# A change to a kernel

A Trainium2 kernel in raw Bass. Each change is traced through the code before it is run; then its result is given, and at the end why.

## The inputs

The reference program's inputs, by name, type and shape:

~~~text
x: float32 [8, 256, 256]
ctx_1024: float32 [8, 256, 256]
g_xattn: float32 [1]
g_ffn: float32 [1]
L0_xattn_Wq: float32 [256, 256]
L0_xattn_Wk: float32 [256, 256]
L0_xattn_Wv: float32 [256, 256]
L0_ffn_Wg: float32 [8, 256]
L0_ffn_W1: float32 [8, 512, 256]
L0_ffn_b1: float32 [8, 512]
L0_ffn_A1: float32 [8, 16, 256]
L0_ffn_B1: float32 [8, 512, 16]
L0_ffn_W2: float32 [8, 256, 512]
L0_ffn_b2: float32 [8, 256]
L0_ffn_A2: float32 [8, 16, 512]
L0_ffn_B2: float32 [8, 256, 16]
L0_ffn_W3: float32 [8, 512, 256]
L0_ffn_b3: float32 [8, 512]
L0_ffn_A3: float32 [8, 16, 256]
L0_ffn_B3: float32 [8, 512, 16]
~~~

## The kernel

This version passes the check below. Parts that the changes do not touch are left out, as marked.

~~~python
from contextlib import ExitStack
import numpy as np
import concourse.bass as bass
from concourse import mybir
F32 = mybir.dt.float32
F32R = mybir.dt.float32r
BF16 = mybir.dt.bfloat16
I32 = mybir.dt.int32
U32 = mybir.dt.uint32
ALU = mybir.AluOpType
ACT = mybir.ActivationFunctionType
AX = mybir.AxisListType.X
P = 128
B, S, D = 8, 256, 256
E, HID, R, K = 8, 512, 16, 2
TOK = B * S
NJ = TOK // P
CH = D // P
HC = HID // P
TPB = S // P
NT_SLOTS = TOK * K // P + E - 1
XBUF = 4
KJ = K * NJ
EPS = 1e-5
GAMMA = 0.96875
KINDS = 3
WCOL = CH * HID
UNITS = 2 * KINDS
UC = WCOL // 2
LCOL = D + HID
LROWS = 3 * R
KEPT = 5
NSTAGE = 6
BCOL = 2 * HID + D
C_TRI, C_IOTA, C_SEG = 0, P, 2 * P
C_HI = 3 * P
C_TILE = C_HI + KJ
C_E = C_TILE + NT_SLOTS
C_P = C_E + E
C_PAD = C_P + 1
C_END = C_PAD + 1
def flamingo(nc, x, ctxT, wqkv, tables, mask, gates_in, w_all, lora, biases, wgT, ident_in, consts, out):
    xn2_d = nc.dram_tensor("xn2_rows", (TOK, D + K), F32, kind="Internal").ap()
    out_rows = out.rearrange("b s d -> (b s) d")
    lora_d = nc.dram_tensor("lora_parts", (E - KEPT, LROWS, KINDS * LCOL), F32, kind="Internal").ap()
    lora_rows = lora_d.rearrange("e (r a) c -> (e r) a c", a=3)
    whole = ExitStack()
    with whole:
        def sb(stack, name, shape, dt=F32):
            return stack.enter_context(nc.sbuf_tensor(name, shape, dt))
        def sem(name):
            return whole.enter_context(nc.semaphore(name))
        bank = [whole.enter_context(nc.psum_tensor(f"bank{i}", [P, 512], F32)) for i in range(8)]
        WH = sb(whole, "WH", [P, E * KINDS * WCOL], F32R)
        WL = sb(whole, "WL", [P, E * KINDS * WCOL], BF16)
        ident = sb(whole, "ident", [P, P])
# ... lines 57 to 80 left out
        LS = [sb(early, f"LS{i}", [P, LCOL], F32R) for i in range(2)]
# ... lines 82 to 91 left out
        BB = sb(whole, "BB", [P, E, BCOL])
# ... lines 93 to 99 left out
        OH = sb(route, "OH", [P, K, E, NJ], BF16); H = sb(route, "H", [P, E, NJ], BF16)
        CNT = sb(route, "CNT", [P, E, NJ]); INC = sb(route, "INC", [P, E, NJ])
# ... lines 102 to 104 left out
        Z = sb(route, "Z", [P, E, NJ]); PO = sb(route, "PO", [P, E, NJ])
        PK = sb(route, "PK", [P, K, E, NJ]); pos = sb(route, "pos", [P, K, NJ])
# ... lines 107 to 109 left out
        AT = sb(route, "AT", [P, KJ, 3, NT_SLOTS], BF16)
        BS = [sb(route, f"BS{i}", [P, KJ // 4, P], BF16) for i in range(2)]
        SV = sb(route, "SV", [P, 3, NT_SLOTS]); val = sb(route, "val", [P, NT_SLOTS])
        gof = sb(route, "gof", [P, NT_SLOTS]); nh = sb(route, "nh", [P, NT_SLOTS])
        ET = sb(route, "ET", [1, NT_SLOTS, E]); ef = sb(route, "ef", [1, NT_SLOTS])
# ... lines 115 to 119 left out
        xh = [sb(tiles, f"xh{p}", [P, D], F32R) for p in range(2)]
        xl = [sb(tiles, f"xl{p}", [P, D], F32R) for p in range(2)]
        xb = [sb(tiles, f"xb{p}", [P, D], BF16) for p in range(2)]
        h1 = sb(tiles, "h1", [P, HID])
        g = sb(tiles, "g", [P, HID])
        gh = sb(tiles, "gh", [P, HID], F32R); gl = sb(tiles, "gl", [P, HID], F32R)
        gb = sb(tiles, "gb", [P, HID], BF16)
# ... lines 127 to 153 left out
        s_h1b, s_h3b, s_b2g = sem("s_h1b"), sem("s_h3b"), sem("s_b2g")
# ... lines 155 to 160 left out
        s_h1, s_h3, s_silu, s_g = sem("s_h1"), sem("s_h3"), sem("s_silu"), sem("s_g")
        s_gT, s_gh, s_gl, s_gb = sem("s_gT"), sem("s_gh"), sem("s_gl"), sem("s_gb")
        s_y, s_ys = sem("s_y"), sem("s_ys")
# ... lines 164 to 168 left out
        def batch_steps(step):
            for s in range(B + 2):
                step(s, s % 2, s < B, 1 <= s <= B, s >= 2)
        def tile_steps(engine, step):
            for i in range(NT_SLOTS):
                step(i, i % XBUF, i == 0, i + 1 < NT_SLOTS)
        def half(s, u):
            return (s - u) // 2
        def pos_wait(eng, sm, val):
            if not isinstance(val, int) or val > 0:
                eng.wait_ge(sm, val)
        def settle(eng):
            eng.sem_inc(s_waited, 1)
# ... lines 182 to 189 left out
        def _(sp):
            def load_x(t, u):
                pos_wait(sp, s_x2, t - 1)
                settle(sp)
                sp.dma_start(xs[u][:], x[t]).then_inc(s_xload[u], 16)
            def load_ctx(t, u):
                pos_wait(sp, s_vproj, t - 1)
                settle(sp)
                sp.dma_start(cx[u][:], ctxT[t]).then_inc(s_ctx[u], 16)
            def load_factors(s, u, kind):
                lb = (u * KINDS + kind) % 2
                pos_wait(sp, s_unit, 2 * (s * KINDS + kind) - 2)
                cols = slice(kind * LCOL, (kind + 1) * LCOL)
                if s == 0 and kind < 2:
                    sp.wait_ge(s_lzero, kind + 1)
                if s >= KEPT:
                    if s == KEPT and kind == 0:
# ... lines 207 to 209 left out
                for part in range(3):
                    if s == 0 and kind == 0:
                        if part == 0:
                            sp.wait_ge(s_lhi, 1)
                        else:
                            sp.wait_ge(s_lround, part)
                            sp.wait_ge(s_lrest[part - 1], KINDS)
                    sp.dma_start(LS[lb][part * R:(part + 1) * R, :].bitcast(F32), lpart[part][s * R:(s + 1) * R, cols].bitcast(F32)
                                 ).then_inc(s_ls[lb], 16)
            def load_weights(s, u, kind):
                for m in (2 * kind, 2 * kind + 1):
                    pos_wait(sp, s_wl, s * UNITS + m - NSTAGE + 1)
                    b = (u * UNITS + m) % NSTAGE
                    sp.dma_start(stage[b][:], w_all[s, m]).then_inc(s_stage[b], 16)
            def load_units(s, u, kind):
                load_factors(s, u, kind)
                if s > 0:
                    load_weights(s, u, kind)
# ... lines 228 to 230 left out
            sp.dma_start(tab[:, 2:4], tables[:, 2:4]).then_inc(s_ktab, 16)
            sp.dma_start(ident[:], ident_in).then_inc(s_vtab, 16)
            sp.dma_start(wq[:, 2], wqkv[:, 2]).then_inc(s_vtab, 16)
            sp.dma_start(lraw, lora).then_inc(s_lraw, 16)
# ... lines 235 to 237 left out
            sp.dma_start(wg[:], wgT).then_inc(s_tab, 16)
            def turn(t, u, more=True, units=True):
                if units:
                    load_units(t - 2, u, 0)
                if more:
                    load_ctx(t, u)
                if units:
                    load_units(t - 2, u, 1)
                    load_units(t - 2, u, 2)
                if more:
                    load_x(t, u)
# ... lines 249 to 256 left out
            sp.wait_ge(s_store, 32 * B)
            sp.wait_ge(s_wl, E * UNITS)
            sp.wait_ge(s_L, B)
            for e in range(E):
                sp.dma_start(BB[:, e, :], biases[e:e + 1, :].to_broadcast([P, BCOL])).then_inc(s_bb, 16)
                if e == 0:
                    sp.wait_ge(s_gates, 1)
# ... lines 264 to 268 left out
        def _(pe):
            def keep_clock(n, src):
                for _ in range(n):
                    nc.tensor.matmul(pW[0][:, :], src[:, 0:P], src[:, 0:512], start=True, stop=True)
# ... lines 273 to 275 left out
            def unit(s, u, m):
                kind, n = m // 2, s * UNITS + m
                i, lb = s * KINDS + kind, (u * KINDS + kind) % 2
                if m % 2 == 0:
                    pe.wait_ge(s_ls[lb], 3 * 16 * ((i - lb) // 2 + 1))
                pos_wait(pe, s_add, n - 1)
                L = LS[lb]
                if kind < 2:
# ... lines 284 to 290 left out
                last.then_inc(s_unit, 1)
            def transposes(src, sig):
                for t in range(TPB):
                    for c in range(CH):
                        last = nc.tensor.transpose(pT[:, c * S + t * P:c * S + (t + 1) * P], src[:, t, c * P:(c + 1) * P],
                                                   ident[:])
                last.then_inc(sig, 1)
            def step(s, u, one, two, three):
                def units(*ms):
                    if two:
                        for m in ms:
                            unit(s - 1, 1 - u, m)
                if one:
                    pe.wait_ge(s_ctx[u], 16 * (half(s, u) + 1))
                    pos_wait(pe, s_krot, s)
                    for m in range(2):
                        for c in range(CH):
# ... lines 308 to 316 left out
                if two:
                    pe.wait_ge(s_kT, 2 * s)
                    pe.wait_ge(s_qT, 2 * s)
                    for kb in range(TPB):
                        o, n = kb * S, S - kb * P
                        for m in range(2):
                            last = nc.tensor.matmul(pS[:, o:o + n], kT[:, m, kb * P:(kb + 1) * P], qT[:, m, kb * P:S],
                                                    start=(m == 0), stop=(m == 1))
                    last.then_inc(s_scores, 1)
                units(0, 1)
                if three:
                    pe.wait_ge(s_xn2T, s - 1)
                    pe.wait_ge(s_qrot, min(s, B))
                    pos_wait(pe, s_L, s - 2)
                    for t in range(TPB):
                        for c in range(CH):
                            last = nc.tensor.matmul(pL[:, t * E:(t + 1) * E], xn2T[:, c, t * P:(t + 1) * P], wg[:, c, :],
                                                    start=(c == 0), stop=(c == CH - 1))
                    last.then_inc(s_logit, 1)
                if two:
                    vv = v[1 - u]
                    pe.wait_ge(s_ret, s)
                    pe.wait_ge(s_v, s)
                    pos_wait(pe, s_x2, s - 1)
                    nc.tensor.matmul(pO[:, 0:D], ret[:, 0:P], vv[:, 0, :], start=True, stop=True)
                    nc.tensor.matmul(pO[:, D:2 * D], ret[:, P:2 * P], vv[:, 0, :], start=True, stop=False)
                    nc.tensor.matmul(pO[:, D:2 * D], ret[:, 2 * P:3 * P], vv[:, 1, :], start=False, stop=True
                                     ).then_inc(s_out, 1)
                if one:
# ... lines 346 to 352 left out
                if one:
                    if not two:
                        pe.wait_ge(s_tab, 4 * 16)
                    pe.wait_ge(s_xnT, s + 1)
                    pos_wait(pe, s_qrot, s)
                    pos_wait(pe, s_L, s - 1)
                    for m in range(2):
                        for c in range(CH):
                            last = nc.tensor.matmul(pQ[:, m * S:(m + 1) * S], wq[:, 0, c, m * P:(m + 1) * P], xnT[:, c, :],
                                                    start=(c == 0), stop=(c == CH - 1))
                    last.then_inc(s_qproj, 1)
                    pos_wait(pe, s_v, s)
                    for t in range(TPB):
                        for c in range(CH):
                            last = nc.tensor.matmul(pV[:, t * D:(t + 1) * D], cx[u][:, c, t * P:(t + 1) * P], wq[:, 2, c, :],
                                                    start=(c == 0), stop=(c == CH - 1))
                    last.then_inc(s_vproj, 1)
                    units(4, 5)
            batch_steps(step)
            Hf = H[:].rearrange("p e j -> p (e j)")
            pe.wait_ge(s_H, 1)
            nc.tensor.matmul(pK[:, 0:P], tri[:], Hf, start=True, stop=True)
            nc.tensor.matmul(pQ[:, 0:P], ones[:], Hf, start=True, stop=True).then_inc(s_rank, 1)
            keep_clock(16, WL)
            q = KJ // 4
            for kj in range(KJ):
                if kj % q == 0:
                    pe.wait_ge(s_bs, kj // q + 1)
                    pe.wait_ge(s_atj, kj // q + 1)
                    pe.wait_ge(s_atp, kj // q + 1)
                last = nc.tensor.matmul(pV[:, 0:3 * NT_SLOTS], BS[kj // q % 2][:, kj % q, :],
                                        AT[:, kj].rearrange("p a i -> p (a i)"), start=(kj == 0), stop=(kj == KJ - 1))
                if kj % q == q - 1:
                    last.then_inc(s_slots, 1)
                    keep_clock(4, WL)
            keep_clock(22, WL)
            pX, pH1, pH3, pG, pY = bank[0], bank[1], bank[2], bank[3], bank[4]
            def x_transposes(i, q):
                pe.wait_ge(s_xg[q], 16 * ((i - q) // XBUF + 1))
                if i > 0:
                    pe.wait_ge(s_xh, i)
                    pe.wait_ge(s_xb, i)
                    pe.wait_ge(s_xl, i)
                for c in range(CH):
                    last = nc.tensor.transpose(pX[:, c * P:(c + 1) * P], xg[q][:, c * P:(c + 1) * P], ident[:])
                last.then_inc(s_xT, 1)
            def up(dst, i, p, e, kind, sig):
                pos_wait(pe, s_h1b if kind == 0 else s_h3b, i)
                for part, (lhs, W, ready) in enumerate(((xh, WH, s_xh), (xl, WH, s_xl), (xb, WL, s_xb))):
                    if kind == 0:
                        pe.wait_ge(ready, i + 1)
                    for c in range(CH):
                        last = nc.tensor.matmul(dst[:, :], lhs[p][:, c * P:(c + 1) * P],
                                                W[:, bass.ds(e * (UNITS * UC) + (2 * kind + c) * UC, HID)],
                                                start=(part == 0 and c == 0), stop=(part == 2 and c == CH - 1))
                last.then_inc(sig, 1)
            def g_transposes(i):
                pe.wait_ge(s_g, i + 1)
                for c in range(HC):
                    last = nc.tensor.transpose(pG[:, c * P:(c + 1) * P], g[:, c * P:(c + 1) * P], ident[:])
                last.then_inc(s_gT, 1)
            def down(i, e):
                pos_wait(pe, s_ys, i)
                for part, (lhs, W, ready) in enumerate(((gh, WH, s_gh), (gl, WH, s_gl), (gb, WL, s_gb))):
                    pe.wait_ge(ready, i + 1)
                    for c in range(HC):
                        last = nc.tensor.matmul(pY[:, 0:D], lhs[:, c * P:(c + 1) * P],
                                                W[:, bass.ds(e * (UNITS * UC) + 4 * UC + c * D, D)],
                                                start=(part == 0 and c == 0), stop=(part == 2 and c == HC - 1))
                last.then_inc(s_y, 1)
            regs = [pe.alloc_register(f"expert{q}") for q in range(XBUF)]
            def expert(q):
                return pe.snap(regs[q], min_val=0, max_val=E - 1)
            def read_expert(i, q):
                pe.reg_load(regs[q], eid[0:1, i:i + 1])
            def tile(i, q, first, more):
                p = q % 2
                up(pH1, i, p, expert(q), 0, s_h1)
                if not first:
                    g_transposes(i - 1)
                if more:
                    x_transposes(i + 1, (q + 1) % XBUF)
                up(pH3, i, p, expert(q), 1, s_h3)
                if more:
                    read_expert(i + 1, (q + 1) % XBUF)
                if not first:
                    down(i - 1, expert((q - 1) % XBUF))
            pe.wait_ge(s_routed, 1)
            read_expert(0, 0)
            x_transposes(0, 0)
            tile_steps(pe, tile)
            g_transposes(NT_SLOTS - 1)
            down(NT_SLOTS - 1, expert((NT_SLOTS - 1) % XBUF))
        @block.scalar
        def _(act):
            act.dma_start(gin[:], gates_in).then_inc(s_gin, 16)
            act.wait_ge(s_gin, 16)
            nc.scalar.activation(tg[:], gin[:], ACT.Tanh).then_inc(s_tg, 1)
            act.wait_ge(s_eps, 1)
            def store_factors(part):
                act.wait_ge(s_lhi, 1)
                if part > 0:
                    act.wait_ge(s_lround, part)
                    act.wait_ge(s_lrest[part - 1], KINDS)
                act.dma_start(lora_rows[:, part, :], lpart[part][KEPT * R:E * R, :].bitcast(F32)).then_inc(s_lstore, 16)
            def round_factors():
                act.wait_ge(s_lraw, 16)
                nc.scalar.activation(lpart[0], lraw, ACT.Copy).then_inc(s_lhi, 1)
            def pair_factors():
                for part, cols in ((1, lB), (2, lA)):
                    for a, b in cols:
                        last = nc.scalar.activation(lpart[part][:, a:b], lraw[:, a:b], ACT.Copy)
                    last.then_inc(s_lround, 1)
            def weight_hi(s, u, m):
                act.wait_ge(s_add, s * UNITS + m + 1)
                nc.scalar.activation(w_dst(WH, s, m), stage[(u * UNITS + m) % NSTAGE][:], ACT.Copy).then_inc(s_wh, 1)
            def normal(src, rs, nm, dst, sig):
                for t in range(TPB):
                    last = nc.scalar.activation(dst[:, t, :], src[:, t, :], ACT.Identity, scale=rs[:, t:t + 1],
                                                bias=nm[:, t:t + 1])
                last.then_inc(sig, 1)
            def first_two(b):
                act.wait_ge(s_top, 2 * b + 2)
                nc.scalar.activation(M2[:, b * TPB:(b + 1) * TPB, :], M8[:, :, 0:K], ACT.Copy).then_inc(s_two, 1)
                nc.scalar.activation(idxf[:, :, b * TPB:(b + 1) * TPB], I8[:, :, 0:K].rearrange("p t k -> p k t"), ACT.Copy
                                     ).then_inc(s_two, 1)
            def step(s, u, one, two, three):
                hi = lambda *ms: [weight_hi(s - 1, 1 - u, m) for m in ms]
                if three:
                    act.wait_ge(s_xn2Tp, s - 1)
                    nc.scalar.activation(xn2T[:].rearrange("p c t -> p (c t)"), pT[:, :], ACT.Copy).then_inc(s_xn2T, 1)
                    if not two:
                        for m in range(4, UNITS):
                            weight_hi(E - 1, 1, m)
                if one:
                    act.wait_ge(s_mv1, s + 1)
                    nc.scalar.activation(sd1[:], mv1[:, :, 1], ACT.Sqrt, bias=eps_t[:]).then_inc(s_sd1, 1)
                    act.wait_ge(s_nm1, s + 1)
                    pos_wait(act, s_xnTp, s)
                    normal(xs[u], rs1, nm1, xn, s_xn)
                if two:
# ... lines 494 to 496 left out
                if one:
                    act.wait_ge(s_xnTp, s + 1)
                    nc.scalar.activation(xnT[:].rearrange("p c t -> p (c t)"), pT[:, :], ACT.Copy).then_inc(s_xnT, 1)
                if s == 0:
                    round_factors()
# ... lines 502 to 511 left out
                if one:
                    act.wait_ge(s_vproj, s + 1)
                    nc.scalar.activation(v[u][:].rearrange("p t d -> p (t d)"), pV[:, :], ACT.Copy).then_inc(s_v, 1)
                if two:
                    if not one:
                        hi(2, 3)
                    rows = bass.ds((s - 1) * S, S)
                    act.wait_ge(s_x2, s)
                    act.wait_ge(s_xn2, s)
# ... lines 521 to 528 left out
            nc.scalar.activation(e2[:], dl[:], ACT.Exp).then_inc(s_e2, 1)
            q = KJ // 4
            for c in range(4):
                act.wait_ge(s_ind, c + 1)
                nc.scalar.activation(AT[:, c * q:(c + 1) * q, 1, :], AT[:, c * q:(c + 1) * q, 2, :], ACT.Copy,
                                     scale=cst[:, C_P:C_P + 1]).then_inc(s_atp, 1)
            pX, pH1, pG = bank[0], bank[1], bank[3]
            def x_parts(i, p):
                act.wait_ge(s_xT, i + 1)
                pos_wait(act, s_h3, i - 1)
                nc.scalar.activation(xh[p][:], pX[:, 0:D], ACT.Copy).then_inc(s_xh, 1)
                nc.scalar.activation(xb[p][:], pX[:, 0:D], ACT.Copy).then_inc(s_xb, 1)
            def g_high(i):
                act.wait_ge(s_gT, i + 1)
                pos_wait(act, s_y, i)
                nc.scalar.activation(gh[:], pG[:, :], ACT.Copy).then_inc(s_gh, 1)
            def g_short(i):
                act.wait_ge(s_gh, i + 1)
                nc.scalar.activation(gb[:], gh[:].bitcast(F32), ACT.Copy).then_inc(s_gb, 1)
            def tile(i, q, first, more):
                p = q % 2
                if not first:
                    g_high(i - 1)
                if more:
                    x_parts(i + 1, 1 - p)
                if not first:
                    g_short(i - 1)
                act.wait_ge(s_h1b, i + 1)
                nc.scalar.activation(h1[:], h1[:], ACT.Silu).then_inc(s_silu, 1)
                e = act.value_load(eid[0:1, i:i + 1], min_val=0, max_val=E - 1)
                act.wait_ge(s_gs, i + 1)
                if i >= 2:
                    act.wait_ge(s_scat[p], 16 * half(i, p))
                nc.scalar.activation(ys[p][:], BB[:, bass.ds(e, 1), 2 * HID:BCOL].rearrange("p o d -> p (o d)"), ACT.Copy,
                                     scale=gs[q]).then_inc(s_b2g, 1)
            act.wait_ge(s_routed, 1)
            act.wait_ge(s_bb, 16 * E)
            x_parts(0, 0)
            tile_steps(act, tile)
            g_high(NT_SLOTS - 1)
            g_short(NT_SLOTS - 1)
        @block.gpsimd
        def _(pool):
            def weight_lo(s, u, m):
                pool.wait_ge(s_wh, s * UNITS + m + 1)
                nc.gpsimd.tensor_tensor(w_dst(WL, s, m), stage[(u * UNITS + m) % NSTAGE][:], w_dst(WH, s, m).bitcast(F32),
                                        ALU.subtract).then_inc(s_wl, 1)
            def rotated(dst, sig):
                nc.gpsimd.tensor_tensor(dst[:, 0, :], tA[:, 0, :], tB[:, 1, :], ALU.subtract).then_inc(sig, 1)
                nc.gpsimd.tensor_tensor(dst[:, 1, :], tA[:, 1, :], tB[:, 0, :], ALU.add).then_inc(sig, 1)
            nc.gpsimd.memset(eps_t[:], EPS).then_inc(s_eps, 1)
            for lb in range(2):
                nc.gpsimd.memset(LS[lb][:].bitcast(F32), 0.0).then_inc(s_lzero, 1)
            pool.wait_ge(s_lhi, 1)
            for a, b in lB[1:]:
                nc.gpsimd.tensor_tensor(lpart[2][:, a:b], lraw[:, a:b], lpart[0][:, a:b].bitcast(F32), ALU.subtract
                                        ).then_inc(s_lrest[1], 1)
            def step(s, u, one, two, three):
                if one:
                    pool.wait_ge(s_krot, s + 1)
                    if two:
                        pool.wait_ge(s_scores, s)
                    rotated(kT, s_kT)
                if two:
                    for m in range(4):
                        weight_lo(s - 1, 1 - u, m)
                if one:
                    pool.wait_ge(s_qrot, s + 1)
                    rotated(qT, s_qT)
                if two:
                    for m in range(4, UNITS):
                        weight_lo(s - 1, 1 - u, m)
            batch_steps(step)
            pool.wait_ge(s_store, 32 * B)
            q = KJ // 4
            for c in range(4):
                pool.wait_ge(s_ind, c + 1)
                nc.gpsimd.tensor_tensor(AT[:, c * q:(c + 1) * q, 0, :], AT[:, c * q:(c + 1) * q, 2, :],
                                        cst[:, C_HI + c * q:C_HI + (c + 1) * q].unsqueeze(2).to_broadcast([P, q, NT_SLOTS]),
                                        ALU.mult).then_inc(s_atj, 1)
            def gather(i):
                q = i % XBUF
                if i >= XBUF:
                    pool.wait_ge(s_xT, i - XBUF + 1)
                    pool.wait_ge(s_gs, i - XBUF + 1)
                nc.gpsimd.indirect_dma_start(out=xg[q][:], out_offset=None, in_=xn2_d,
                                             in_offset=bass.IndirectOffsetOnAxis(ap=gidx[:, i:i + 1], axis=0)
                                             ).then_inc(s_xg[q], 16)
            def scatter(i):
                p = i % 2
                if i >= 1:
                    pool.wait_ge(s_scat[1 - p], 16 * ((i + p) // 2))
                pool.wait_ge(s_ys, i + 1)
                nc.gpsimd.indirect_dma_start(out=out_rows, out_offset=bass.IndirectOffsetOnAxis(ap=sidx[:, i:i + 1], axis=0),
                                             in_=ys[p][:], in_offset=None, bounds_check=TOK - 1,
                                             oob_is_err=False, compute_op=ALU.add).then_inc(s_scat[p], 16)
            pool.wait_ge(s_routed, 1)
            pool.wait_ge(s_gates_d, 16)
            for i in range(XBUF - 1):
                gather(i)
            for i in range(NT_SLOTS):
                if i + XBUF - 1 < NT_SLOTS:
                    gather(i + XBUF - 1)
                if i >= 1:
                    scatter(i - 1)
            scatter(NT_SLOTS - 1)
        @block.vector
        def _(dve):
            def add(s, u, m):
                n, b = s * UNITS + m, (u * UNITS + m) % NSTAGE
                dve.wait_ge(s_unit, n + 1)
                dve.wait_ge(s_stage[b], 16 * ((n - b) // NSTAGE + 1))
                nc.vector.tensor_tensor(stage[b][:], pW[m % 2][:, :], stage[b][:], ALU.add).then_inc(s_add, 1)
            def rotate(bankt, which, row, sig=None):
                dst = (tA, tB)[row]
                t = tab[:, which + row, :].unsqueeze(1).to_broadcast([P, 2, S])
                last = nc.vector.tensor_tensor(dst[:], bankt[:, :].rearrange("p (m t) -> p m t", m=2), t, ALU.mult)
                if sig is not None:
                    last.then_inc(sig, 1)
            norms = [0]
            def sums(src, st):
                for t in range(TPB):
                    last = nc.vector.bn_stats(st[:, t, :], src[:, t, :])
                last.then_inc(s_ln, 1)
                norms[0] += 1
                return norms[0]
            def variance(st, mv, sig, n):
                dve.wait_ge(s_ln, n)
                for t in range(TPB):
                    last = nc.vector.bn_aggr(mv[:, t, :], st[:, t, :])
                last.then_inc(sig, 1)
            def scale(sd, rs):
                nc.vector.reciprocal(rs[:], sd[:]).then_inc(s_ln, 1)
                norms[0] += 1
                return norms[0]
            def shift(mv, rs, nm, sig, n):
                dve.wait_ge(s_ln, n)
                for t in range(TPB):
                    last = nc.vector.tensor_scalar(nm[:, t:t + 1], mv[:, t, 0:1], rs[:, t:t + 1], -1.0, ALU.mult, ALU.mult)
                last.then_inc(sig, 1)
            nc.vector.memset(idle_x, 0.0).then_inc(s_idle, 1)
            dve.wait_ge(s_xload[0], 16)
# ... lines 671 to 674 left out
            def factor_rests():
                dve.wait_ge(s_lhi, 1)
                for part, a, b in [(1, a, b) for a, b in lA] + [(2, *lB[0])]:
                    nc.vector.tensor_tensor(lpart[part][:, a:b], lraw[:, a:b], lpart[0][:, a:b].bitcast(F32), ALU.subtract
                                            ).then_inc(s_lrest[part - 1], 1)
            early_sums = [0]
            def step(s, u, one, two, three):
                b = s - 2
                weight = lambda m: add(s - 1, 1 - u, m)
                def row_maxima():
                    dve.wait_ge(s_logit, b + 1)
                    nc.vector.tensor_copy(L8[:], pL[:, 0:TPB * E].rearrange("p (t e) -> p t e", t=TPB)).then_inc(s_L, 1)
                def sorted_eight():
                    dve.wait_ge(s_L, b + 1)
                    pos_wait(dve, s_two, 2 * b)
                    for t in range(TPB):
                        last = nc.vector.max(M8[:, t, :], L8[:, t, :])
                    last.then_inc(s_top, 1)
                def indices():
                    dve.wait_ge(s_top, 2 * b + 1)
                    for t in range(TPB):
                        last = nc.vector.max_index(I8[:, t, :], M8[:, t, :], L8[:, t, :])
                    last.then_inc(s_top, 1)
                if one:
                    dve.wait_ge(s_kproj, s + 1)
                    pos_wait(dve, s_qT, 2 * s)
                    rotate(pK, 2, 0)
                    if s > 0:
# ... lines 703 to 710 left out
                if two:
                    dve.wait_ge(s_scores, s)
                    pos_wait(dve, s_out, s - 1)
                    nc.vector.tensor_tensor(ret[:, 0:2 * P], pS[:, 0:2 * P], msk[:], ALU.mult)
                    nc.vector.tensor_tensor(ret[:, 2 * P:3 * P], pS[:, 2 * P:3 * P], msk[:, 0:P], ALU.mult).then_inc(s_ret, 1)
                    weight(0)
                    weight(1)
# ... lines 718 to 724 left out
                if two:
                    if s == 1:
                        dve.wait_ge(s_tg, 1)
                    pos_wait(dve, s_store, 32 * (s - 1))
                    dve.wait_ge(s_out, s)
                    nc.vector.scalar_tensor_tensor(x2[:].rearrange("p t d -> p (t d)"), pO[:, :], tg[:, 0:1],
                                                   xs[1 - u][:].rearrange("p t d -> p (t d)"), ALU.mult, ALU.add
                                                   ).then_inc(s_x2, 1)
                if two:
# ... lines 734 to 740 left out
                    dve.wait_ge(s_sd2, s)
                    pos_wait(dve, s_xn2, s - 1)
                    shift(mv2, rs2, nm2, s_nm2, scale(sd2, rs2))
                    if not one:
# ... lines 745 to 753 left out
                if s + 1 < B:
                    dve.wait_ge(s_xload[1 - u], 16 * (half(s + 1, 1 - u) + 1))
                    early_sums[0] = sums(xs[1 - u], st1)
                if one and two:
                    weight(4)
                    weight(5)
            batch_steps(step)
            done = [0]
            def then(ins):
                done[0] += 1
                ins.then_inc(s_r, 1)
                dve.wait_ge(s_r, done[0])
            col = lambda c, n: cst[:, c:c + n]
            dve.wait_ge(s_two, 2 * B)
            dve.wait_ge(s_wl, E * UNITS)
            dve.wait_ge(s_store, 32 * B)
            dve.wait_ge(s_cst, 16)
            nc.vector.tensor_tensor(dl[:], M2[:, :, 1], M2[:, :, 0], ALU.subtract).then_inc(s_dl, 1)
            nc.vector.tensor_copy(tri[:], col(C_TRI, P))
            nc.vector.memset(ones[:], 1.0)
# ... lines 774 to 777 left out
            then(last)
            nc.vector.tensor_tensor(H[:], OH[:, 0], OH[:, 1], ALU.add).then_inc(s_H, 1)
            dve.wait_ge(s_e2, 1)
            then(nc.vector.tensor_scalar(den[:], e2[:], 1.0, None, ALU.add))
            then(nc.vector.reciprocal(wa[:], den[:]))
            then(nc.vector.tensor_tensor(wb[:], e2[:], wa[:], ALU.mult))
            nc.vector.tensor_scalar(gate[:, :, 0], wa[:], tg[:, 1:2], None, ALU.mult)
            nc.vector.tensor_scalar(gate[:, :, 1], wb[:], tg[:, 1:2], None, ALU.mult).then_inc(s_gates, 1)
            dve.wait_ge(s_rank, 1)
            flat = lambda t: t[:].rearrange("p e j -> p (e j)")
            then(nc.vector.tensor_copy(flat(CNT), pQ[:, 0:P]))
            then(nc.vector.tensor_tensor_scan(flat(INC), col(C_SEG, P), flat(CNT), 0.0, ALU.mult, ALU.add))
            then(nc.vector.tensor_scalar(ti[:], INC[:, :, NJ - 1], float(P - 1), None, ALU.add))
            then(nc.vector.tensor_scalar(ts[:], ti[:], 7, None, ALU.arith_shift_right))
            then(nc.vector.tensor_copy(nt[:], ts[:]))
            then(nc.vector.tensor_tensor_scan(tend[:], one8[:], nt[:], 0.0, ALU.mult, ALU.add))
            nc.vector.tensor_tensor(base[:], tend[:], nt[:], ALU.subtract)
            then(nc.vector.tensor_tensor(Z[:], INC[:], CNT[:], ALU.subtract))
            then(nc.vector.scalar_tensor_tensor(PO[:], base[:].unsqueeze(2).to_broadcast([P, E, NJ]), float(P), Z[:],
                                                ALU.mult, ALU.add))
            then(nc.vector.tensor_tensor(flat(Z), pK[:, 0:P], flat(PO), ALU.add))
            for k in range(K):
                last = nc.vector.tensor_tensor(PK[:, k], OH[:, k], Z[:], ALU.mult)
            then(last)
            then(nc.vector.reduce_sum(pos[:], PK[:].rearrange("p k e j -> p k j e"), axis=AX))
# ... lines 803 to 809 left out
            for c in range(4):
                r = slice(c * q, (c + 1) * q)
                nc.vector.tensor_tensor(AT[:, r, 2, :], col(C_TILE, NT_SLOTS).unsqueeze(1).to_broadcast([P, q, NT_SLOTS]),
                                        tlf[:, r].unsqueeze(2).to_broadcast([P, q, NT_SLOTS]), ALU.is_equal).then_inc(s_ind, 1)
                if c >= 2:
                    dve.wait_ge(s_slots, c - 1)
                nc.vector.tensor_tensor(BS[c % 2][:], col(C_IOTA, P).unsqueeze(1).to_broadcast([P, q, P]),
                                        slf[:, r].unsqueeze(2).to_broadcast([P, q, P]), ALU.is_equal).then_inc(s_bs, 1)
            then(nc.vector.tensor_tensor(ET[:], cst[0:1, C_TILE:C_TILE + NT_SLOTS].unsqueeze(2).to_broadcast([1, NT_SLOTS, E]),
                                         tend[0:1, :].unsqueeze(1).to_broadcast([1, NT_SLOTS, E]), ALU.is_ge))
            then(nc.vector.reduce_sum(ef[:], ET[:], axis=AX))
            then(nc.vector.tensor_scalar(eid[:], ef[:], float(E - 1), None, ALU.min))
            dve.wait_ge(s_slots, 4)
            then(nc.vector.tensor_copy(SV[:].rearrange("p a i -> p (a i)"), pV[:, 0:3 * NT_SLOTS]))
            nc.vector.tensor_scalar(nh[:], SV[:, 2, :], -1.0, 1.0, ALU.mult, ALU.add)
            then(nc.vector.scalar_tensor_tensor(val[:], SV[:, 0, :], float(P), SV[:, 1, :], ALU.mult, ALU.add))
            then(nc.vector.tensor_scalar(is1[:], val[:], float(TOK), None, ALU.is_ge))
            nc.vector.tensor_scalar(is0[:], is1[:], -1.0, 1.0, ALU.mult, ALU.add)
            then(nc.vector.scalar_tensor_tensor(gof[:], is1[:], -float(TOK), val[:], ALU.mult, ALU.add))
            nc.vector.tensor_copy(gidx[:], gof[:])
            nc.vector.scalar_tensor_tensor(sidx[:], nh[:], col(C_PAD, 1), gof[:], ALU.mult, ALU.add).then_inc(s_routed, 1)
            pX, pH1, pH3, pG, pY = bank[0], bank[1], bank[2], bank[3], bank[4]
            def gates_of(i, q):
                dve.wait_ge(s_xg[q], 16 * ((i - q) // XBUF + 1))
                pos_wait(dve, s_gs, i)
                nc.vector.tensor_tensor(g0, xg[q][:, D:D + 1], is0[:, i:i + 1], ALU.mult).then_inc(s_g0, 1)
                dve.wait_ge(s_g0, i + 1)
                nc.vector.scalar_tensor_tensor(gs[q], xg[q][:, D + 1:D + 2], is1[:, i:i + 1], g0,
                                               ALU.mult, ALU.add).then_inc(s_gs, 1)
            def x_rest(i, p):
                dve.wait_ge(s_xh, i + 1)
                dve.wait_ge(s_xb, i + 1)
                nc.vector.tensor_tensor(xl[p][:], pX[:, 0:D], xh[p][:].bitcast(F32), ALU.subtract).then_inc(s_xl, 1)
            def g_rest(i):
                dve.wait_ge(s_gh, i + 1)
                nc.vector.tensor_tensor(gl[:], pG[:, :], gh[:].bitcast(F32), ALU.subtract).then_inc(s_gl, 1)
            def biased(dst, src, i, e, kind, ready, sig):
                dve.wait_ge(ready, i + 1)
                b = BB[:, bass.ds(e, 1), kind * HID:(kind + 1) * HID].rearrange("p o h -> p (o h)")
                nc.vector.tensor_tensor(dst[:], src[:, :], b, ALU.add).then_inc(sig, 1)
            def product(i, e):
                biased(g, pH3, i, e, 1, s_h3, s_h3b)
                dve.wait_ge(s_silu, i + 1)
                dve.wait_ge(s_h3b, i + 1)
                nc.vector.tensor_tensor(g[:], g[:], h1[:], ALU.mult).then_inc(s_g, 1)
            def result(i, q):
                p = q % 2
                dve.wait_ge(s_y, i + 1)
                dve.wait_ge(s_b2g, i + 1)
                nc.vector.scalar_tensor_tensor(ys[p][:], pY[:, 0:D], gs[q], ys[p][:], ALU.mult, ALU.add).then_inc(s_ys, 1)
            def tile(i, q, first, more):
                p = q % 2
                e = dve.value_load(eid[0:1, i:i + 1], min_val=0, max_val=E - 1)
                if more:
                    gates_of(i + 1, (q + 1) % XBUF)
                pos_wait(dve, s_g, i)
                biased(h1, pH1, i, e, 0, s_h1, s_h1b)
                if not first:
                    g_rest(i - 1)
                if more:
                    x_rest(i + 1, 1 - p)
                product(i, e)
                if not first:
                    result(i - 1, (q - 1) % XBUF)
            dve.wait_ge(s_routed, 1)
            dve.wait_ge(s_bb, 16 * E)
            x_rest(0, 0)
            gates_of(0, 0)
            tile_steps(dve, tile)
            g_rest(NT_SLOTS - 1)
            result(NT_SLOTS - 1, (NT_SLOTS - 1) % XBUF)
def shape_tables():
    f = np.float32
    base = (np.arange(0, D, 2, dtype=f) + f(0.4 * D)) / f(1.4 * D)
    at = np.arange(S, dtype=f)
    scale = np.power(base[None, :], (at[:, None] / f(512.0))).astype(f)
    freqs = (f(1.0) / np.power(f(10000.0), np.arange(D // 2, dtype=f) / f(D // 2))).astype(f)
    angle = (at[:, None] * freqs[None, :]).astype(f)
    sin, cos = np.sin(angle).astype(f), np.cos(angle).astype(f)
    inv = f(1.0) / scale
    tabs = np.stack([cos * scale, sin * scale, cos * inv, sin * inv], 0)
    tabs = np.ascontiguousarray(tabs.transpose(2, 0, 1)).astype(f)
    u, v = np.arange(S, dtype=f)[None, :], np.arange(P, dtype=f)[:, None]
    first = np.where(u >= v, np.power(f(GAMMA), np.maximum(u - v, 0)), 0).astype(f)
    return tabs, first
def routing_constants():
    c = np.zeros((P, C_END), np.float32)
    p = np.arange(P)
    c[:, C_TRI:C_TRI + P] = p[:, None] < p[None, :]
    c[:, C_IOTA:C_IOTA + P] = p[None, :]
    c[:, C_SEG:C_SEG + P] = (p % NJ != 0)[None, :]
    c[:, C_HI:C_HI + KJ] = np.arange(KJ)[None, :]
    c[:, C_TILE:C_TILE + NT_SLOTS] = np.arange(NT_SLOTS)[None, :]
    c[:, C_E:C_E + E] = np.arange(E)[None, :]
    c[:, C_P] = p
    c[:, C_PAD] = TOK + p
    return c
def kernel(**inputs):
    import concourse.bacc as bacc
    from concourse.bass_utils import run_bass_kernel_spmd
    a = {k: np.asarray(v) for k, v in inputs.items()}
    order = np.concatenate([np.arange(0, D, 2), np.arange(1, D, 2)])
    chunks = lambda w: w.reshape(-1, P, w.shape[-1]).transpose(1, 0, 2).reshape(P, -1)
    qkv = np.stack([chunks(a["L0_xattn_Wq"].T[:, order]), chunks(a["L0_xattn_Wk"].T[:, order]),
                    chunks(a["L0_xattn_Wv"].T)], 1)
    f = lambda n: a["L0_ffn_" + n]
    w_all = np.stack([np.stack([chunks(f("W1")[e].T), chunks(f("W3")[e].T), chunks(f("W2")[e].T)]) for e in range(E)])
    w_all = w_all.reshape(E, KINDS, P, 2, UC).transpose(0, 1, 3, 2, 4).reshape(E, UNITS, P, UC)
    lora = np.concatenate([np.concatenate([f("A1")[e], f("B1")[e].T, f("A3")[e], f("B3")[e].T, f("A2")[e], f("B2")[e].T], 1)
                           for e in range(E)])
    tabs, mask = shape_tables()
    arrays = {
        "x": a["x"].reshape(B, TPB, P, D).transpose(0, 2, 1, 3),
        "ctxT": a["ctx_1024"].transpose(0, 2, 1).reshape(B, CH, P, S).transpose(0, 2, 1, 3),
        "wqkv": qkv.reshape(P, 3, CH, D),
        "tables": tabs,
        "mask": mask,
# ... lines 927 to 929 left out
        "biases": np.concatenate([f("b1"), f("b3"), f("b2")], 1),
        "wgT": chunks(f("Wg").T).reshape(P, CH, E),
        "ident": np.eye(P, dtype=np.float32),
        "consts": routing_constants(),
    }
    arrays = {k + "_in": np.ascontiguousarray(v) for k, v in arrays.items()}
    nc = bacc.Bacc("TRN2", target_bir_lowering=False, num_devices=1)
    args = [nc.dram_tensor(k, v.shape, mybir.dt.from_np(v.dtype), kind="ExternalInput").ap() for k, v in arrays.items()]
    out = nc.dram_tensor("out", (B, S, D), F32, kind="ExternalOutput").ap()
# ... lines 939 to 942 left out
~~~

## The check

Each version is built for the chip and then run in the instruction-level simulator with its race detector on. The run must end, and the outputs must be finite and agree with the reference within bounds. A version can fail by a data race, a semaphore race, a deadlock, NaN or inf, wrong values, a read of memory that it has not written, or a refusal by the build. The simulator fills memory that was never written with NaN and refuses most reads of bytes that still belong to an earlier tile.

## Change 1, to the kernel above

~~~diff
--- before.py
+++ after.py
@@ -406,6 +406,32 @@
                                                 W[:, bass.ds(e * (UNITS * UC) + (2 * kind + c) * UC, HID)],
                                                 start=(part == 0 and c == 0), stop=(part == 2 and c == CH - 1))
                 last.then_inc(sig, 1)
+            HH = HID // 2
+            def up_halves(dst, i, p, e, kind, sig):
+                pos_wait(pe, s_h3b, i)
+                for h in range(2):
+                    for part, (lhs, W) in enumerate(((xh, WH), (xl, WH), (xb, WL))):
+                        for c in range(CH):
+                            last = nc.tensor.matmul((dst, bank[5])[h][:, h * HH:(h + 1) * HH], lhs[p][:, c * P:(c + 1) * P],
+                                                    W[:, bass.ds(e * (UNITS * UC) + (2 * kind + c) * UC + h * HH, HH)],
+                                                    start=(part == 0 and c == 0), stop=(part == 2 and c == CH - 1))
+                    last.then_inc(sig, 1)
+            def g_transposes_half(i, h):
+                pe.wait_ge(s_g, i + 1 + h)
+                for c in range(h * HC // 2, (h + 1) * HC // 2):
+                    last = nc.tensor.transpose(bank[(3, 0)[h]][:, c * P:(c + 1) * P], g[:, c * P:(c + 1) * P], ident[:])
+                last.then_inc(s_gT, 1)
+            def down_halves(i, e):
+                pos_wait(pe, s_ys, i)
+                for h in range(2):
+                    for part, (lhs, W, ready) in enumerate(((gh, WH, s_gh), (gl, WH, s_gl), (gb, WL, s_gb))):
+                        pe.wait_ge(ready, i + 1 + h)
+                        for c in range(h * HC // 2, (h + 1) * HC // 2):
+                            last = nc.tensor.matmul(pY[:, 0:D], lhs[:, c * P:(c + 1) * P],
+                                                    W[:, bass.ds(e * (UNITS * UC) + 4 * UC + c * D, D)],
+                                                    start=(h == 0 and part == 0 and c == 0),
+                                                    stop=(h == 1 and part == 2 and c == HC - 1))
+                last.then_inc(s_y, 1)
             def g_transposes(i):
                 pe.wait_ge(s_g, i + 1)
                 for c in range(HC):
@@ -432,7 +458,7 @@
                     g_transposes(i - 1)
                 if more:
                     x_transposes(i + 1, (q + 1) % XBUF)
-                up(pH3, i, p, expert(q), 1, s_h3)
+                (up if more else up_halves)(pH3, i, p, expert(q), 1, s_h3)
                 if more:
                     read_expert(i + 1, (q + 1) % XBUF)
                 if not first:
@@ -441,8 +467,9 @@
             read_expert(0, 0)
             x_transposes(0, 0)
             tile_steps(pe, tile)
-            g_transposes(NT_SLOTS - 1)
-            down(NT_SLOTS - 1, expert((NT_SLOTS - 1) % XBUF))
+            for h in range(2):
+                g_transposes_half(NT_SLOTS - 1, h)
+            down_halves(NT_SLOTS - 1, expert((NT_SLOTS - 1) % XBUF))
         @block.scalar
         def _(act):
             act.dma_start(gin[:], gates_in).then_inc(s_gin, 16)
@@ -565,8 +592,16 @@
             act.wait_ge(s_bb, 16 * E)
             x_parts(0, 0)
             tile_steps(act, tile)
-            g_high(NT_SLOTS - 1)
-            g_short(NT_SLOTS - 1)
+            HH = HID // 2
+            act.wait_ge(s_y, NT_SLOTS - 1)
+            for h in range(2):
+                act.wait_ge(s_gT, NT_SLOTS + h)
+                nc.scalar.activation(gh[:, h * HH:(h + 1) * HH], bank[(3, 0)[h]][:, h * HH:(h + 1) * HH], ACT.Copy
+                                     ).then_inc(s_gh, 1)
+            for h in range(2):
+                act.wait_ge(s_gh, NT_SLOTS + h)
+                nc.scalar.activation(gb[:, h * HH:(h + 1) * HH], gh[:, h * HH:(h + 1) * HH].bitcast(F32), ACT.Copy
+                                     ).then_inc(s_gb, 1)
         @block.gpsimd
         def _(pool):
             def weight_lo(s, u, m):
@@ -852,6 +887,16 @@
                 dve.wait_ge(s_silu, i + 1)
                 dve.wait_ge(s_h3b, i + 1)
                 nc.vector.tensor_tensor(g[:], g[:], h1[:], ALU.mult).then_inc(s_g, 1)
+            HH = HID // 2
+            def product_halves(i, e):
+                dve.wait_ge(s_silu, i + 1)
+                for h in range(2):
+                    r = slice(h * HH, (h + 1) * HH)
+                    dve.wait_ge(s_h3, i + 1 + h)
+                    b = BB[:, bass.ds(e, 1), HID + h * HH:HID + (h + 1) * HH].rearrange("p o h -> p (o h)")
+                    nc.vector.tensor_tensor(g[:, r], (pH3, bank[5])[h][:, r], b, ALU.add).then_inc(s_h3b, 1)
+                    dve.wait_ge(s_h3b, i + 1 + h)
+                    nc.vector.tensor_tensor(g[:, r], g[:, r], h1[:, r], ALU.mult).then_inc(s_g, 1)
             def result(i, q):
                 p = q % 2
                 dve.wait_ge(s_y, i + 1)
@@ -868,7 +913,7 @@
                     g_rest(i - 1)
                 if more:
                     x_rest(i + 1, 1 - p)
-                product(i, e)
+                (product if more else product_halves)(i, e)
                 if not first:
                     result(i - 1, (q - 1) % XBUF)
             dve.wait_ge(s_routed, 1)
@@ -876,7 +921,10 @@
             x_rest(0, 0)
             gates_of(0, 0)
             tile_steps(dve, tile)
-            g_rest(NT_SLOTS - 1)
+            for h in range(2):
+                r = slice(h * HH, (h + 1) * HH)
+                dve.wait_ge(s_gh, NT_SLOTS + h)
+                nc.vector.tensor_tensor(gl[:, r], bank[(3, 0)[h]][:, r], gh[:, r].bitcast(F32), ALU.subtract).then_inc(s_gl, 1)
             result(NT_SLOTS - 1, (NT_SLOTS - 1) % XBUF)
 def shape_tables():
     f = np.float32
~~~

### Trace

1. Hunks in the diff's order.
- PE helpers: `up_halves` (banks 2 and 5, `s_h3` twice), `g_transposes_half` (banks 3 and 0, `s_gT` twice), `down_halves` (bank 4, waits on `s_gh`, `s_gl`, `s_gb`, one `s_y`).
- PE `tile`: the pH3 projection uses `up_halves` when `more` is false.
- PE tail: two half transposes, then `down_halves`.
- ACT tail: `g_high` and `g_short` become half writes of `gh` and `gb`, after `act.wait_ge(s_y, NT_SLOTS - 1)`.
- DVE: `product_halves` (halves of `g`; `s_h3b` and `s_g` twice), chosen for the last tile.
- DVE tail: `gl` is written in halves.

2. Constants. NT_SLOTS = 2048*2/128 + 7 = 39, so the last tile is i = 38, with q = 2 and p = 0. HID = 512, HH = 256, HC = 4, CH = 2, UC = 2*512/2 = 512. Tiles 0 (`first`, `more`) and 20 (middle) have `more` true, so they use `up` and `product`; only tile 38 takes the new path. Every semaphore of the group gains one per tile, so s_h3, s_h3b, s_g, s_gT, s_gh, s_gl and s_gb reach 38 from tiles 0 to 37.

3. `up_halves` indices. The weight start is `e * 3072 + (2 + c) * 512 + h * 256`, width 256. For c = 0 the halves cover 1024..1279 and 1280..1535, and for c = 1 they cover 1536..2047. Together these are the columns that `up` reads with kind 1. Outputs are bank 2 columns 0..255 and bank 5 columns 256..511, each within 2 KiB. Each half has one start (part 0, c 0) and one stop (part 2, c 1). The operands keep the pairs F32R/F32R and BF16/BF16.

4. Is `xh/xl/xb` ready without waits in `up_halves`? `up(pH1, 38, ...)` runs earlier on PE with kind 0 and executes `pe.wait_ge(ready, i + 1)` for all three at 39. Those waits precede the new reads.

5. Is bank 2 free? The last reader is `biased(g, pH3, 37, ...)`, whose increment takes s_h3b to 38. `pos_wait(pe, s_h3b, i)` asks for 38, so the write follows the read.

6. Is bank 5 free? The name it carries in the batch phase is in the left-out lines 164 to 168. Whichever it is, the printed readers of the earlier phases come before tile work. DVE reads precede `.then_inc(s_routed, 1)` on that engine, the last being the pV copy wrapped in `then(...)`. The printed ACT evacuations signal s_xnT, s_xn2T or s_v and feed work that finished before routing. PE waits `s_routed` before tile 0. `keep_clock` writes are PE's own. No tile helper other than the new `up_halves` and `product_halves` names bank 5.

7. A start in one half might disturb the other. The Trainium skill's PSUM page says that the first matmul of a group clears written bits over the whole 2 KiB bank on its quadrants. The halves are in banks 2 and 5, so half 1 cannot clear half 0, and DVE may read bank 2 while PE writes bank 5.

8. DVE `product_halves(38)`. It waits s_silu 39, then s_h3 39, reads bank 2 columns 0..255 with bias columns 512..767, and sets s_h3b 39. After `dve.wait_ge(s_h3b, i + 1 + h)` it multiplies and sets s_g 39. For h = 1 it waits s_h3 40, reads bank 5 columns 256..511 with bias 768..1023, and sets s_h3b 40 and s_g 40. The bias span equals kind 1 of `biased`. Both PSUM reads are single PSUM inputs, and both SBUF inputs of the product start at partition 0.

9. Could `g` be overwritten while `g_transposes(37)` still reads it? PE issues that transpose before `up_halves(38)`. The skill's TensorE page states that matmuls start and complete in program order, and the transpose is a matmul, so s_h3 at 39 implies that it completed. This closes for both halves.

10. Moving the s_silu wait ahead of the bias add could close a cycle. ACT reaches Silu of tile 38 after `g_high(37)` (s_gT 38, s_y 37) and `g_short(37)`, and needs s_h1b 39. DVE issued `biased(h1, ...)` before the product. PE issues `g_transposes(37)` from s_g 38, already reached by tile 37, and s_y 37 comes from `down(36)` in PE tile 37. None needs tile 38's product.

11. PE after `up_halves`: `down(37)` waits s_ys 37 and the three ready counts at 38, and sets s_y 38. DVE `result(37)` consumes that after the product and sets s_ys 38. PE then waits s_g 39 and s_g 40, both already issued before `result(37)` on DVE.

12. Tail transposes. For h = 0, c = 0, 1 write bank 3 columns 0..255 and s_gT becomes 39. For h = 1, c = 2, 3 write bank 0 columns 256..511 after s_g 40 and s_gT becomes 40. Bank 3's readers were ACT and DVE for tile 37; PE waited s_gh 38 and s_gl 38 in `down(37)`. Bank 0's readers were `x_parts(38)` (xh and xb) and `x_rest(38)`; PE waited all three at 39 in step 4. There is no transpose of a tile 39, because `more` is false.

13. ACT tail. `act.wait_ge(s_y, NT_SLOTS - 1)` is 38, so `down(37)` no longer reads `gh` or `gb`. The half copies read bank 3 columns 0..255 at s_gT 39 and bank 0 columns 256..511 at s_gT 40, exactly the written columns, giving s_gh 39 and 40. The `gb` halves wait s_gh 39 and 40, giving s_gb 39 and 40.

14. DVE tail. `gl` half h waits s_gh 39 + h. Does this let it collide with ACT in one bank? At 39 ACT's bank 3 read is complete and its next read is of bank 0. At 40 ACT's bank 0 read is complete and only SBUF work remains. PE writes to those banks ended at s_gT 39 and 40, implied by s_gh. The old `gl` reader, `down(37)`, is behind both the ACT s_y wait and DVE's own `result(37)`.

15. `down_halves`. s_ys 38 frees bank 4. h = 0 needs gh, gl and gb at 39 and reads chunks 0, 1; h = 1 needs 40 and reads chunks 2, 3. Start occurs once (h 0, part 0, c 0) and stop once (h 1, part 2, c 3), a single group of 12 matmuls. The gb half 0 comes after gh half 1 on ACT, which needs only s_gT 40; PE issued both transposes first, so no cycle forms. The final increment lies outside the h loop, giving s_y 39, which `result(38)` awaits.

16. Could the extra counts satisfy another wait early? Values 40 occur only in tile 38 or the tail. Each semaphore has one incrementing engine for these counts, in order: PE for s_h3 and s_gT, DVE for s_h3b, s_g and s_gl, ACT for s_gh and s_gb. Each half waits its exact value, and no printed tile wait on them is left pending. `HH` is defined in each engine's function before use, in the DVE tail also.

17. Values. The halves cover all 512 hidden columns once. Only the order of summation in the last down projection changes, from part-major to half-major, a rounding-level change in fp32.

18. Weighing. No certain or possible fault was found. The riskiest access is the transpose into bank 0, the bank that held x data. It is closed by the waits on xh, xl and xb at 39 inside `up(pH1, 38, ...)`. The first use of bank 5 rests on `pe.wait_ge(s_routed, 1)` and partly on unprinted aliases. The forecast is that the version passes.

Verdict before the run: it passes the check (chance of passing: 93 in 100).

### Result

The version passed the check. It also gave the right result on a Trainium2 chip.

## Why change 1 passed

A near version failed with a data race:

~~~text
PsumBankConflict: PSUM bank conflict (core 0): DVE READ(bank2) and the earlier PE WRITE(bank2) both use PSUM bank 2, partitions 0-31, and nothing orders them: the earlier instruction is PE instruction #1560 and engine DVE is only synchronized with PE instructions through #1554.
Prior Instruction I-6083 :  PE Matmult out=[dt.float32@bank2_set+256:[[512, 128], [1, 256]]] in=[dt.bfloat16@WL_set:R[PE_tmp_6081][[24576, 128], [1, 256]], dt.bfloat16@xb0_set+128:[[256, 128], [1, 128]]] start_tensor_calc=False stop_tensor_calc=True tile_size=(128, 128) tile_position=(0, 0)  update:S[s_h3]++1
[cut]
~~~

From that version to this one:

~~~diff
--- before.py
+++ after.py
@@ -413,5 +413,5 @@
                     for part, (lhs, W) in enumerate(((xh, WH), (xl, WH), (xb, WL))):
                         for c in range(CH):
-                            last = nc.tensor.matmul(dst[:, h * HH:(h + 1) * HH], lhs[p][:, c * P:(c + 1) * P],
+                            last = nc.tensor.matmul((dst, bank[5])[h][:, h * HH:(h + 1) * HH], lhs[p][:, c * P:(c + 1) * P],
                                                     W[:, bass.ds(e * (UNITS * UC) + (2 * kind + c) * UC + h * HH, HH)],
                                                     start=(part == 0 and c == 0), stop=(part == 2 and c == CH - 1))
@@ -895,5 +895,5 @@
                     dve.wait_ge(s_h3, i + 1 + h)
                     b = BB[:, bass.ds(e, 1), HID + h * HH:HID + (h + 1) * HH].rearrange("p o h -> p (o h)")
-                    nc.vector.tensor_tensor(g[:, r], pH3[:, r], b, ALU.add).then_inc(s_h3b, 1)
+                    nc.vector.tensor_tensor(g[:, r], (pH3, bank[5])[h][:, r], b, ALU.add).then_inc(s_h3b, 1)
                     dve.wait_ge(s_h3b, i + 1 + h)
                     nc.vector.tensor_tensor(g[:, r], g[:, r], h1[:, r], ALU.mult).then_inc(s_g, 1)
~~~

The place most likely to break is the early release inside `up_halves`. After the first six matmuls s_h3 reaches 39, DVE passes `dve.wait_ge(s_h3, i + 1 + h)` and reads bank 2, while PE goes straight on to half 1 with no wait. Disjoint columns would not help: the rule, in the Trainium skill's PSUM page and in the message, is that two engines may not use one bank and quadrant unordered. `(dst, bank[5])[h]` on PE and `(pH3, bank[5])[h]` on DVE put half 1 in bank 5.

The near version kept `dst` and `pH3` for both halves. Its message names a PE matmul at bank2+256 with stop true and `S[s_h3]++`, #1560, which is the last matmul of half 1. DVE was synchronized only through #1554, six earlier (three parts times CH = 2), the last matmul of half 0. So the reader is likely the half-0 bias add.

The tail applies the same split through `bank[(3, 0)[h]]`: ACT reads bank 3 while PE may write bank 0, and DVE reads each bank only after `dve.wait_ge(s_gh, NT_SLOTS + h)`. The reuse of bank 0 is held by the waits on s_xh, s_xl and s_xb at 39 in `up(pH1, 38, ...)`.

The trace in hindsight. The forecast was right. Step 7 decided it, noting that "DVE may read bank 2 while PE writes bank 5"; steps 12 to 14 did the same for banks 3 and 0. Recounted: 39 slots, last tile 38 with q = 2 and p = 0, weight starts 1024, 1280, 1536 and 1792 within an expert's 3072, and 12 matmuls in `down_halves` all agree. Step 7 argued first from cleared written bits, a lesser matter here, since each half closes its group before the next begins. Step 6 rested partly on left-out lines for what bank 5 held earlier; the pass settles that for the simulator, and the separate correct run on a Trainium2 chip shows no harm there. Step 18 named bank 0 the riskiest access, whereas the near version broke at the bank 2 and 5 split.

To carry over. When a change signals part of a PSUM result early so that another engine can read it while TensorE continues, check that the next part's writes go to a different bank or quadrant, or are ordered after that read. Disjoint columns of one bank do not separate the engines.
